# Aggregated bias: one matmul for the whole batch, a DRAM round trip and a broadcast DMA per chunk, replacing the per-chunk outer product on GpSimd and ones-matmul on TensorE

A Trainium2 kernel in raw Bass, reviewed for correctness before it was run.

## The reference

~~~python
import numpy as np
import jax
import jax.numpy as jnp
def _softmax(x, axis=-1):
    return jax.nn.softmax(x, axis=axis)
def _gelu(x):
    return jax.nn.gelu(x, approximate=True)
def _silu(x):
    return jax.nn.silu(x)
def _sigmoid(x):
    return jax.nn.sigmoid(x)
def _layernorm(x, axis=-1, eps=1e-05):
    m = jnp.mean(x, axis=axis, keepdims=True)
    v = jnp.var(x, axis=axis, keepdims=True)
    return (x - m) / jnp.sqrt(v + eps)
def _scatter_add(tgt, idx, src, axis=0):
    return tgt.at[idx].add(src)
def _segment_sum(src, seg, n):
    return jax.ops.segment_sum(src, seg, n)
kernel_name = 'mk_adaln_ffn_d1_seqx_r4_18b7fc'
def setup_inputs(seed: int=0):
    np.random.seed(seed)
    _w = jnp.asarray
    def _rec_inputs():
        import jax
        import jax.numpy as jnp
        _rk = jax.random.key(seed)
        x = -0.000125 + 0.9999 * jax.random.normal(jax.random.fold_in(_rk, 1), (64, 64, 1024), jnp.float32)
        _lenS = 64 - jax.random.randint(jax.random.fold_in(_rk, 7), (64,), 0, max(1, 64 // 4) + 1, jnp.int32)
        _lenS2 = 64 - jax.random.randint(jax.random.fold_in(_rk, 8), (64,), 0, max(1, 64 // 4) + 1, jnp.int32)
        cond_128 = 0.0061147 + 1.02565 * jax.random.normal(jax.random.fold_in(_rk, 11), (64, 128), jnp.float32)
        return (x, cond_128)
    x, cond_128 = _rec_inputs()
    def _L0_cond_setup():
        import jax, jax.numpy as jnp
        import numpy as np
        K = 8
        T = 1.0
        D_EMBD = 128
        IN_C = 64
        OUT_C = 64
        BS = 32
        H = 1024
        HID = 128
        key = jax.random.key(seed)
        ks = jax.random.split(key, 10)
        s = lambda fan_in: 1.0 / np.sqrt(fan_in)
        return {'x': jax.random.normal(ks[0], (BS, IN_C, H), dtype=jnp.float32), 'embedding': jax.random.normal(ks[1], (BS, D_EMBD), dtype=jnp.float32), 'W0': jax.random.normal(ks[2], (D_EMBD, HID), dtype=jnp.float32) * s(D_EMBD), 'b0': jnp.zeros((HID,), dtype=jnp.float32), 'W1': jax.random.normal(ks[3], (HID, HID), dtype=jnp.float32) * s(HID), 'b1': jnp.zeros((HID,), dtype=jnp.float32), 'W2': jax.random.normal(ks[4], (HID, K), dtype=jnp.float32) * s(HID), 'b2': jnp.zeros((K,), dtype=jnp.float32), 'weight': jax.random.normal(ks[5], (K, OUT_C, IN_C, 1), dtype=jnp.float32) * s(IN_C), 'bias_k': jax.random.normal(ks[6], (K, OUT_C), dtype=jnp.float32) * 0.1}
    _L0_cond_all = _L0_cond_setup()
    _L0_cond_in = {k: v for k, v in _L0_cond_all.items() if k in ('W0', 'b0', 'W1', 'b1', 'W2', 'b2', 'weight', 'bias_k')}
    del _L0_cond_all
    def _L0_ffn_setup():
        import jax, jax.numpy as jnp
        import numpy as np
        EPS = 1e-05
        def _bitlinear(x, w):
            scale = jnp.mean(jnp.abs(w))
            q = jnp.round(jnp.clip(w / (scale + EPS), -1.0, 1.0))
            deq = q * scale
            return x @ deq.T
        key = jax.random.key(seed)
        k1, k2, k3, k4 = jax.random.split(key, 4)
        B, S, H, I = (4, 512, 1024, 2752)
        return {'hidden_states': jax.random.normal(k1, (B, S, H), dtype=jnp.float32), 'w_gate': jax.random.normal(k2, (I, H), dtype=jnp.float32) * 0.02, 'w_up': jax.random.normal(k3, (I, H), dtype=jnp.float32) * 0.02, 'w_down': jax.random.normal(k4, (H, I), dtype=jnp.float32) * 0.02}
    _L0_ffn_all = _L0_ffn_setup()
    _L0_ffn_in = {k: v for k, v in _L0_ffn_all.items() if k in ('w_gate', 'w_up', 'w_down')}
    del _L0_ffn_all
    return {'x': x, 'cond_128': cond_128, 'L0_cond_W0': _L0_cond_in['W0'], 'L0_cond_b0': _L0_cond_in['b0'], 'L0_cond_W1': _L0_cond_in['W1'], 'L0_cond_b1': _L0_cond_in['b1'], 'L0_cond_W2': _L0_cond_in['W2'], 'L0_cond_b2': _L0_cond_in['b2'], 'L0_cond_weight': _L0_cond_in['weight'], 'L0_cond_bias_k': _L0_cond_in['bias_k'], 'L0_ffn_w_gate': _L0_ffn_in['w_gate'], 'L0_ffn_w_up': _L0_ffn_in['w_up'], 'L0_ffn_w_down': _L0_ffn_in['w_down']}
def reference(x, cond_128, L0_cond_W0, L0_cond_b0, L0_cond_W1, L0_cond_b1, L0_cond_W2, L0_cond_b2, L0_cond_weight, L0_cond_bias_k, L0_ffn_w_gate, L0_ffn_w_up, L0_ffn_w_down):
    import jax
    import jax.numpy as jnp
    def _L0_cond_ref(x, embedding, W0, b0, W1, b1, W2, b2, weight, bias_k):
        import jax, jax.numpy as jnp
        import numpy as np
        K = 8
        T = 1.0
        D_EMBD = 128
        IN_C = 64
        OUT_C = 64
        BS = 32
        H = 1024
        HID = 128
        h = jax.nn.gelu(embedding @ W0 + b0, approximate=False)
        h = jax.nn.gelu(h @ W1 + b1, approximate=False)
        att = jax.nn.softmax((h @ W2 + b2) / T, axis=-1)
        agg_w = jnp.einsum('bk,koi->boi', att, weight[..., 0])
        agg_b = att @ bias_k
        out = jnp.einsum('boi,bih->boh', agg_w, x) + agg_b[:, :, None]
        return out
    def _L0_ffn_ref(hidden_states, w_gate, w_up, w_down):
        import jax, jax.numpy as jnp
        import numpy as np
        EPS = 1e-05
        def _bitlinear(x, w):
            scale = jnp.mean(jnp.abs(w))
            q = jnp.round(jnp.clip(w / (scale + EPS), -1.0, 1.0))
            deq = q * scale
            return x @ deq.T
        gate = _bitlinear(hidden_states, w_gate)
        up = _bitlinear(hidden_states, w_up)
        inter = gate * up
        out = _bitlinear(inter, w_down)
        return out
    x = x + _L0_ffn_ref(_L0_cond_ref(x, cond_128, L0_cond_W0, L0_cond_b0, L0_cond_W1, L0_cond_b1, L0_cond_W2, L0_cond_b2, L0_cond_weight, L0_cond_bias_k), L0_ffn_w_gate, L0_ffn_w_up, L0_ffn_w_down)
    return x
_drawn_inputs = setup_inputs
def setup_inputs(seed=0):
    import zlib
    import numpy as np
    out = dict(_drawn_inputs(seed))
    spreads = {'L0_cond_b0': (0.0, 0.8), 'L0_cond_b1': (0.0, 2.0), 'L0_cond_b2': (0.0, 2.0)}
    factors = {'cond_128': 7.162,
     'L0_cond_W0': 6.831,
     'L0_cond_W1': 6.348,
     'L0_cond_W2': 6.016,
     'L0_cond_weight': 2.848,
     'L0_cond_bias_k': 8.0,
     'L0_ffn_w_gate': 2.936,
     'L0_ffn_w_up': 2.809,
     'L0_ffn_w_down': 2.813}
    for name, (base, spread) in spreads.items():
        noise = np.random.default_rng([zlib.crc32(name.encode()), seed]).standard_normal(out[name].shape)
        drawn = base * np.exp(spread * noise) if base else spread * noise
        out[name] = jnp.asarray(drawn.astype(out[name].dtype))
    for name, factor in factors.items():
        out[name] = (out[name] * factor).astype(out[name].dtype)
    return out
~~~

## The kernel before

This version passed the check below.

Parts that the change does not touch are left out, as marked.

~~~python
import concourse.bass as bass
from concourse import mybir
from contextlib import ExitStack
def adaln_ternary_ffn(nc: bass.Bass, x, cond, w0, b0, w1, b1, w2, b2, wk, bias_k, w_gate, w_up, w_down, out):
    f32, bf16, f16, f8, i32 = (mybir.dt.float32, mybir.dt.bfloat16, mybir.dt.float16,
                               mybir.dt.float8e4, mybir.dt.int32)
    ALU, ACT, AX = mybir.AluOpType, mybir.ActivationFunctionType, mybir.AxisListType
    P = 128
    B, C, H = x.shape
    F = w_gate.shape[0]
    NK = wk.shape[0]
    EPS = 1e-5
    TOK = 512
    NT = TOK // P
    NC = B * C // TOK
    BC = TOK // C
    KH = H // P
    FT = F // P
    FR = F - FT * P
    assert FR == 64 and C == 64
    GU = 2 * FT + 1
    UP = FT + 1
    HB = H // TOK
    DN = NT * HB
    OO = P // NK
    OG = C // OO
    CT = 1024
    DP = -(-F // CT)
    L1_LOG = 13
    PROD = 2.0 ** -15
    EXPONENT = 0x7F800000
    NG, ND = FT + 1, KH * DP
    NQ = 2 * NG + ND
# ... lines 34 to 42 left out
    SLOTS = ([("xr", t) for t in range(4)] + [("raw", 0)], [("wd", i) for i in range(5)],
# ... lines 44 to 51 left out
    HOLD = 9
# ... lines 53 to 61 left out
    SUM_DVE = (0, 1, 7, 10, 17, 21)
# ... lines 63 to 66 left out
    NM = 4
    SCD = 3
    HALF = TOK // 2
    KQ = KH // 2
    NPR = FT // 2
    NS = NPR + 1
    RING = 3
    BLK = KQ * P
    PART = 7 * BLK
    FIRST = 2
    A11, A21, A12, A22, S1, S2, S3, S4 = range(8)
    GRP = NPR // 2
    NCB = 2 * NPR + 1 + NPR
    OPERAND = {"P1": A11, "P6": S2, "P5": S1, "P2": A12, "P7": S3, "P4": A22, "P3": S4}
    SLOT = {"P1": 0, "P2": 1, "P4": 2, "P5": 3, "P6": 4, "P7": 5, "P3": 6}
    QUADS = ("P1", 0), ("P1", 1), ("P5", 0), ("P6", 0), ("P6", 1), ("P5", 1), ("P7", 0), ("P7", 1)
    DOWN = (QUADS + (("P4", 0), ("P4", 1), ("P3", 0), ("P2", 0), ("P2", 1), ("P3", 1)),
            QUADS + (("D", 0), ("D", 1), ("P4", 0), ("P4", 1), ("P3", 0), ("P2", 0), ("P2", 1), ("P3", 1)))
    ND2 = len(DOWN[0]) + len(DOWN[1])
    CHAIN = {"P1": "B", "P6": "B", "P7": "B", "P4": "B", "P2": "B", "P5": "C", "P3": "C", "D": "D"}
    AFTER = {"P6": "P1", "P7": "P6", "P4": "P7", "P2": "P4", "P3": "P5"}
    OUT = {"P1": (0, 0), "P2": (0, 0), "P6": (0, 1), "P3": (0, 1), "P4": (2, 0), "P7": (2, 1), "P5": (2, 1), "D": (2, 1)}
    BLOCK = {"P1": 0, "P6": 1, "P5": 2, "P2": 3, "P7": 4, "P4": 5, "P3": 6}
# ... lines 90 to 118 left out
    with ctx:
        def sb(name, shape, dt):
            return ctx.enter_context(nc.sbuf_tensor(name, shape, dt))
        def sem(name):
            return ctx.enter_context(nc.semaphore(name))
# ... lines 124 to 126 left out
        wdT = sb("wdT", [P, FT + 1, H], f8)
        inter = sb("inter", [P, FT, TOK], f32)
        inter_r = sb("inter_r", [P, TOK], f16)
        yp = sb("yp", [P, KH, 2, TOK], f16)
        ys = sb("ys", [P, KH, TOK], f32)
        xa = sb("xa", [P, NT, H], f32)
        xr = sb("xr", [P, NT, H], f32)
        aT = sb("aT", [P, B // 2, C], f32)
        ablk = sb("ablk", [P, NT, P], f32)
        bprod = sb("bprod", [NK, TOK], f32)
        bbc = sb("bbc", [P, TOK], f32)
        prod = sb("prod", [P, 2, TOK], f32)
        g_r = sb("g_r", [P, TOK], f32)
        hi_r = sb("hi_r", [P, TOK], f16)
        ab = sb("ab", [P, 2, TOK], bf16)
        l1 = sb("l1", [P, TOK], bf16)
        p2 = sb("p2", [P, TOK], f32)
        p2b = l1[0:1, :]
        scl = bbc
# ... lines 146 to 198 left out
        def agg_copy(h, g):
# ... lines 200 to 202 left out
            for e in range(2):
                nc.vector.tensor_copy(dst[e * C:(e + 1) * C, :, h * half:(h + 1) * half, g],
                                      src[e * C:(e + 1) * C, :, :, e]).then_inc(s_aggv, 1)
        def block_diagonal(eng, c, h):
            return eng.tensor_copy(ablk[h * C:(h + 1) * C, :, h * C:(h + 1) * C],
                                   aT[h * C:(h + 1) * C, bass.ds(c * NT, NT), :]).then_inc(s_ablk, 1)
        ps = [ctx.enter_context(nc.psum_tensor(f"ps{i}", [P, TOK], f32)) for i in range(8)]
        GUB, DNB, YB = ps[0:4], ps[4:6], ps[6:8]
        PB, PC, PA, WRB = (ps[0], ps[1]), (ps[2], ps[3]), ps[4], ps[5]
        DBANK = ({"B": (ps[5], ps[4]), "C": (ps[0], ps[2])},
                 {"B": (ps[1], ps[4]), "C": (ps[3], ps[5]), "D": (ps[0], ps[2])})
        wcomb = nc.dram_tensor("wcomb", [NS, 2, P, PART // 4], f32).ap()
        dcomb = nc.dram_tensor("dcomb", [NPR, P, PART // 4], f32).ap()
        wd_flat = wdT[:, :, :].rearrange("p a n -> p (a n)")
        it_flat = inter[:, :, :].rearrange("p a n -> p (a n)")
        wg_flat = wgT[:, :, :].rearrange("p a n -> p (a n)")
        wu_flat = wuT[:, :, :].rearrange("p a n -> p (a n)")
        msk_flat = msk[:, :, :].rearrange("p m n -> p (m n)")
        def ring(p, h, b, k):
            at = ((p % RING) * 2 + h) * PART + b * BLK + k * P
            return wg_flat[:, at:at + P]
        def stage(i):
            return (raw5[:, :].bitcast(f8), msk_flat)[i % 2][:, 0:PART]
# ... lines 226 to 243 left out
        PAIRW = PART * 2 // 4
# ... lines 245 to 290 left out
        s_thr = sem("s_thr")
        s_gt = sem("s_gt")
        s_gtv = sem("s_gtv")
        s_q = sem("s_q")
        s_t = sem("s_t")
        s_te = sem("s_te")
        s_x = sem("s_x")
        s_xr = sem("s_xr")
        s_ablk = sem("s_ablk")
        s_bprod = sem("s_bprod")
        s_bb = sem("s_bb")
        s_bbv = sem("s_bbv")
        s_y = sem("s_y")
        s_yv = sem("s_yv")
        s_abs = sem("s_abs")
        s_l1 = sem("s_l1")
        s_norm = sem("s_norm")
        s_pos = sem("s_pos")
        s_p2 = sem("s_p2")
        s_p2b = sem("s_p2b")
        s_scl = sem("s_scl")
        s_p2T = sem("s_p2T")
# ... lines 313 to 362 left out
        def _(sp):
# ... lines 364 to 369 left out
                              (wk_sb[:, :, 1, :], wk.rearrange("k (a g) i z -> (k a) g (i z)", g=OG))))}
            def load_x(c):
                sp.dma_start(xa[:, :, :], xt[bass.ds(c * NT, NT), :, :].rearrange("t p h -> p t h")).then_inc(s_x, 16)
            def store(c):
                for d in range(DN):
                    t, n = d // HB, d % HB
                    sp.wait_ge(s_o, DN * c + d + 1)
                    sp.dma_start(ot[c * NT + t, :, n * TOK:(n + 1) * TOK],
                                 xr[:, t, n * TOK:(n + 1) * TOK]).then_inc(s_st[t], 16)
            last_in = {}
            for e, (n, _, _, s) in enumerate(loads):
                if e in small:
                    for dst, src in small[e][1]:
                        sp.dma_start(dst, src).then_inc(small[e][0], 16)
                if e == 4:
                    load_x(0)
                if s in last_in:
                    n0, _, quant, _ = loads[last_in[s]]
                    if quant:
                        sp.wait_ge(s_q, n0 + 1)
                    else:
                        act, count = sum_count(summed.index(last_in[s]))
                        sp.wait_ge(s_sum_act if act else s_sum_dve, count)
                elif s[0] == "ys":
                    sp.wait_ge(s_yhi, KH)
                    sp.wait_ge(s_ylo, KH)
                last_in[s] = e
                sp.dma_start(raw(e), tiles[n][0]).then_inc(s_raw[s], 16)
            sp.wait_ge(s_xr, NT)
            sp.wait_ge(s_y, KH)
            load_x(1)
            store(0)
            def next_x(c):
                sp.wait_ge(s_xr, NT * c + NT)
                sp.wait_ge(s_y, KH * c + KH)
                load_x(c + 1)
            def ring_load(p):
                at = (p % RING) * 2 * PART
                if p < NPR:
                    dst = wg_flat[:, at:at + 2 * PART].bitcast(f32).rearrange("p (h n) -> p h n", h=2)
                    sp.dma_start(dst, wcomb[p].rearrange("h p n -> p h n")).then_inc(s_ring[p % RING], 16)
                else:
                    sp.dma_start(wg_flat[:, at:at + PART].bitcast(f32), wcomb[p, 0]).then_inc(s_ring[p % RING], 16)
            def next_pairs(c):
                for p, before in ((0, NPR - 1), (1, NPR), (2, NPR - 2)):
                    sp.wait_ge(s_m3, NS * (c - FIRST) + before + 1)
                    ring_load(p)
            def down_load(g):
                dst = wd_flat[:, 0:GRP * PART].bitcast(f32).rearrange("p (q n) -> p q n", q=GRP)
                sp.dma_start(dst, dcomb[g * GRP:(g + 1) * GRP].rearrange("q p n -> p q n")).then_inc(s_wd, 16)
            def pairs(c):
                for p in range(RING, NS):
                    sp.wait_ge(s_m3, NS * (c - FIRST) + p - RING + 1)
                    ring_load(p)
                    if p == 8:
                        sp.wait_ge(s_dn, DN * FIRST + ND2 * (c - FIRST) + len(DOWN[0]))
                        down_load(1)
            def store2(c):
                for d, (what, j) in enumerate(DOWN[1]):
                    if d >= len(QUADS):
                        t, n = OUT[what][0] + j, OUT[what][1]
                        sp.wait_ge(s_o, DN * FIRST + ND2 * (c - FIRST) + len(DOWN[0]) + d + 1)
                        sp.sem_inc(s_turn_sp, 1)
                        sp.dma_start(ot[c * NT + t, :, n * TOK:(n + 1) * TOK],
                                     xr[:, t, n * TOK:(n + 1) * TOK]).then_inc(s_st[t], 16)
            next_x(1)
            sp.wait_ge(s_gu, GU + FT)
            for i in range(2):
                sp.wait_ge(s_wst[i], 16 * ((NCB + 1 - i) // 2))
            for p in range(RING):
                ring_load(p)
            store(1)
            sp.wait_ge(s_dn, DN * FIRST)
            down_load(0)
            def chunk(c):
# ... lines 445 to 447 left out
                store2(c)
                sp.wait_ge(s_dn, DN * FIRST + ND2 * (c - FIRST) + ND2)
                down_load(0)
            chunk(FIRST)
# ... lines 452 to 455 left out
            for t in range(NT):
                sp.wait_ge(s_st[t], 16 * HB * NC)
        def raw_arrived(eng, e):
            s = loads[e][3]
            eng.wait_ge(s_raw[s], 16 * sum(x[3] == s for x in loads[:e + 1]))
        @block.gpsimd
        def _(pool):
            nc.gpsimd.memset(identb[:, :], 0.0).then_inc(s_ident0, 1)
            nc.gpsimd.memset(ident, 0.0).then_inc(s_ident0, 1)
            nc.gpsimd.memset(ones[:, :], 1.0)
            nc.gpsimd.memset(onesb[:, :], 1.0)
            nc.gpsimd.memset(wsum[:, :], 0.0)
            nc.gpsimd.memset(ablk[:, :, :], 0.0)
            pool.wait_ge(s_ident0, 2)
            for m in (ident, identb[:, :]):
                nc.gpsimd.affine_select(out=m, in_=m, compare_op=ALU.not_equal, fill=1.0, base=0,
                                        pattern=[[-1, P]], channel_multiplier=1).then_inc(s_ident, 1)
            def next_chunk(c):
                nc.gpsimd.tensor_tensor(
                    bprod[:, :].rearrange("k (b o) -> k b o", o=C),
                    attT[:, bass.ds(c * BC, BC)].unsqueeze(2).broadcast_to([NK, BC, C]),
                    biask[:, :].unsqueeze(1).broadcast_to([NK, BC, C]), ALU.mult).then_inc(s_bprod, 1)
                if isinstance(c, int) and c == 0:
                    return
                for h in range(2):
                    pool.wait_ge(s_bprod if h == 0 else s_ablk, c + 1 if h == 0 else 2 * c + 1)
                    pool.sem_inc(s_turn_pool, 1)
                    block_diagonal(nc.gpsimd, c, h)
            pool.wait_ge(s_cv, 8)
            pool.wait_ge(s_cond3, 48)
            next_chunk(0)
            pool.wait_ge(s_scl, 1)
            for k in range(SCD, KH):
                nc.gpsimd.tensor_tensor(ys[:, k, :], ys[:, k, :], scl[:, :], ALU.mult).then_inc(s_yscp, 1)
            for n in range(1, NQ, 2):
                m = min(n // NG, 2)
                raw_arrived(pool, q_load[n])
                pool.wait_ge(s_thr, m + 1)
                if n >= 4:
                    pool.wait_ge(s_q, n - 3)
                elif n == 3:
                    pool.wait_ge(s_ysc, SCD)
                    pool.wait_ge(s_yscp, KH - SCD)
                rows, cols = tiles[n][1:]
                nc.gpsimd.tensor_scalar(gts[n // 2 % 2][0:rows, 0:cols], raw(q_load[n]),
                                        thr[0:rows, m:m + 1], None, ALU.is_gt).then_inc(s_gt, 1)
            def chunk(c):
                pool.wait_ge(s_y, KH * c + KH)
                pool.wait_ge(s_bb, c + 1)
                next_chunk(c + 1)
            pool.wait_ge(s_aggv, 4 * OG)
            chunk(0)
            chunk(1)
            for i in range(NCB):
                pool.wait_ge(s_comb, i + 1)
                dst = wcomb[i // 2, i % 2] if i <= 2 * NPR else dcomb[i - 2 * NPR - 1]
                nc.gpsimd.dma_start(dst, stage(i).bitcast(f32)).then_inc(s_wst[i % 2], 16)
            with pool.Fori(2, NC - 1) as c:
                chunk(c)
        @block.tensor
        def _(pe):
            def mm(o, l, r, start=True, stop=True):
                return nc.tensor.matmul(o, l, r, start=start, stop=stop)
            pe.wait_ge(s_ident, 2)
            pe.wait_ge(s_cond, 48)
            nc.tensor.transpose(ps[0][:, 0:B], cond_sb, ident[0:B, 0:B]).then_inc(s_pe, 1)
            pe.wait_ge(s_cv, 1)
            mm(ps[1][:, 0:B], w0_sb, condT).then_inc(s_pe, 1)
            pe.wait_ge(s_ca, 1)
            pe.wait_ge(s_cond2, 64)
            mm(ps[2][:, 0:B], w1_sb, h1).then_inc(s_pe, 1)
            pe.wait_ge(s_ca, 2)
            mm(ps[3][0:B, 0:NK], h2, w2_sb).then_inc(s_pe, 1)
            pe.wait_ge(s_cv, 6)
            nc.tensor.transpose(ps[4][0:NK, 0:B], att, ident[0:B, 0:B]).then_inc(s_pe, 1)
            pe.wait_ge(s_cv, 7)
            nc.tensor.transpose(ps[5][:, 0:B], attr, ident[0:B, 0:B]).then_inc(s_pe, 1)
            pe.wait_ge(s_cv, 11)
            pe.wait_ge(s_cond3, 48)
            def agg_w(h, g):
                if h:
                    pe.wait_ge(s_aggv, 2 * (g + 1))
                mm(ps[g][:, :], wk_sb[:, g, :, :].rearrange("p d i -> p (d i)"),
                   attd[:, h, :, :].rearrange("p o b -> p (o b)")).then_inc(s_agg, 1)
            for g in range(OG):
                agg_w(0, g)
            def agg_b(c):
                pe.wait_ge(s_bprod, c + 1)
                if not (isinstance(c, int) and c == 0):
                    pe.wait_ge(s_p2v, c)
                mm(YB[1][:, :], ones[0:NK, :], bprod[:, :]).then_inc(s_bb, 1)
            def conv(c, k):
                if k == 0:
                    pe.wait_ge(s_x, 16 * (c + 1))
                    pe.wait_ge(s_ablk, 2 * (c + 1))
                if k == 1:
                    pe.wait_ge(s_bbv, c + 1)
                if k >= 2:
                    pe.wait_ge(s_yv, KH * c + k - 1)
                for t in range(NT):
                    last = mm(YB[k % 2][:, t * P:(t + 1) * P], xa[:, t, k * P:(k + 1) * P], ablk[:, t, :])
                last.then_inc(s_y, 1)
            def norms(c):
                pe.wait_ge(s_l1, KH * (c + 1))
                mm(YB[0][:, :], onesb[:, :], l1[:, :]).then_inc(s_norm, 1)
            def norms_T(c):
                pe.wait_ge(s_p2b, c + 1)
# ... lines 563 to 565 left out
            def total(m):
                pe.wait_ge(s_tot, m + 1)
                pe.wait_ge(s_sum_act, sum(on_act[:(NG, 2 * NG, NQ)[m]]))
                if m == 0:
                    pe.wait_ge(s_pos, 1)
                else:
                    pe.wait_ge(s_mean, m)
                mm(YB[0][:, 0:1], ones[:, :], tot[:, m:m + 1]).then_inc(s_totm, 1)
            def transpose(n):
                rows, cols = tiles[n][1:]
                pe.wait_ge(s_q, n + 1)
                if n >= 2:
                    pe.wait_ge(s_te, n - 1)
# ... lines 579 to 700 left out
            def down_group(c, g, more):
                n, done = NS * (c - FIRST), DN * FIRST + ND2 * (c - FIRST) + g * len(DOWN[0])
                for d, (what, j) in enumerate(DOWN[g]):
# ... lines 704 to 720 left out
                    elif what == "D":
                        pe.wait_ge(s_c12 if j else s_i21, n + NS)
                        if j == 0:
                            pe.wait_ge(s_ulo, UP * FIRST + 2 * (c - FIRST) + 2)
                    waited(c)
                    if what == "D":
# ... lines 727 to 741 left out
                    if more and g and d == 4:
                        norms_T(c + 1)
            def downs(c, more):
                for d in range(DN):
                    down(c, d)
                    if more and d == 0:
                        norms(c + 1)
                    if more and d == 1:
                        norms_T(c + 1)
            agg_b(0)
            for k in range(KH):
                conv(0, k)
                if k % 2:
                    agg_w(1, k // 2)
            norms(0)
            norms_T(0)
            total(0)
            for what, n in order0:
                if what == "T" and n != 1:
# ... lines 761 to 763 left out
                elif what == "G":
                    if n == 0:
                        pe.wait_ge(s_te, 1)
                    else:
                        pe.wait_ge(s_te, n + 1)
                    group(0, n)
                elif what == "U":
                    pe.wait_ge(s_te, NG + n + 1)
                    group(0, FT + n)
                    if n == UP - 3:
                        agg_b(1)
            for k in range(KH):
                conv(1, k)
            downs(0, True)
            def chunk(c, more):
                for j in range(GU):
                    group(c, j)
                    if more and j == UP + 9:
                        agg_b(c + 1)
                    if more and j - UP - 11 in range(KH):
                        conv(c + 1, j - UP - 11)
                downs(c, more)
            chunk(1, True)
            def pairs(c, more):
                for p in range(NS):
                    if p == GRP + 1:
                        down_group(c, 0, more)
                    product(c, p, "P1")
                    product(c, p, "P2")
                    if p:
                        product(c, p - 1, "P4")
                    if more and p == 1:
                        agg_b(c + 1)
                    if more and p - 2 in range(KH):
                        conv(c + 1, p - 2)
                    product(c, p, "P6")
                    product(c, p, "P5")
                    if p:
                        product(c, p - 1, "P3")
                    product(c, p, "P7")
                if more:
                    norms(c + 1)
# ... lines 806 to 814 left out
        def _(act):
# ... lines 816 to 822 left out
            def hi_y(c, k):
                if isinstance(c, int) and c == 0 and k >= SCD:
                    act.wait_ge(s_yscp, k - SCD + 1)
                else:
                    act.wait_ge(s_ysc, KH * c + k + 1 - (0 if isinstance(c, int) and c == 0 else KH - SCD))
                nc.scalar.copy(yp[:, k, 0, :], ys[:, k, :]).then_inc(s_yhi, 1)
            def residual(c, t):
                act.wait_ge(s_x, 16 * (c + 1))
                if isinstance(c, int) and c == 0:
                    act.wait_ge(s_q, 1 + max(n for n, e in q_load.items() if loads[e][3] == ("xr", t)))
                else:
                    act.wait_ge(s_st[t], 16 * HB * c)
                nc.scalar.copy(xr[:, t, :], xa[:, t, :]).then_inc(s_xr, 1)
            def raw_sum(i):
                e = summed[i]
                n = loads[e][0]
# ... lines 839 to 845 left out
                dst = junk[:, a % 2 * CT:(a % 2 + 1) * CT] if i < NG else g_r[:, :].bitcast(bf16)
                nc.scalar.activation(dst[0:rows, 0:tiles[n][2]], raw(e), ACT.Abs,
                                     accum_out=wsum[0:rows, col:col + 1]).then_inc(s_sum_act, 1)
            act.wait_ge(s_pe, 2)
            nc.scalar.activation(h1, ps[1][:, 0:B], ACT.Gelu, bias=b0_sb).then_inc(s_ca, 1)
            act.wait_ge(s_pe, 3)
            nc.scalar.activation(h2, ps[2][:, 0:B], ACT.Gelu, bias=b1_sb).then_inc(s_ca, 1)
            act.wait_ge(s_cv, 3)
            nc.scalar.activation(ex, lg, ACT.Exp, bias=nmx, accum_out=esum).then_inc(s_ca, 1)
            for n in (2, 3):
                raw_sum(n)
            def copy_T(n):
                act.wait_ge(s_t, n + 1)
                bank = ps8[4 + n % 2]
                pairs = bank[:, 0:KH * P].rearrange("p (q f i) -> p i q f", f=P, i=2)
                def blocks(dst):
                    return dst.rearrange("p (i q) f -> p i q f", i=2)
                if n < 2 * NG:
                    f = hidden(n)
                    if f < FT:
# ... lines 866 to 868 left out
                    rows = tiles[n][1]
                    nc.scalar.copy(blocks(dst), pairs[:, :, :, 0:rows], saturate=False).then_inc(s_te, 1)
                    return
                r, m = divmod(n - 2 * NG, DP)
# ... lines 873 to 889 left out
            def gate(c, f):
# ... lines 891 to 893 left out
                if isinstance(c, int) and c == 0:
                    for n, e in q_load.items():
                        if loads[e][3] == ("inter", f // 2):
                            act.wait_ge(s_q, n + 1)
                nc.scalar.copy(inter[:, f, :], GUB[f % 4][:, :]).then_inc(s_gv, 1)
            def up(c, u):
# ... lines 900 to 1008 left out
        def _(dve):
            V = nc.vector
            def raw_sum(i):
                e = summed[i]
                n = loads[e][0]
# ... lines 1014 to 1017 left out
            dve.wait_ge(s_pe, 1)
            V.tensor_copy(condT, ps[0][:, 0:B]).then_inc(s_cv, 1)
            dve.wait_ge(s_pe, 4)
            V.tensor_tensor(lg, ps[3][0:B, 0:NK], b2_sb, ALU.add).then_inc(s_cv, 1)
            dve.wait_ge(s_cv, 2)
            V.tensor_reduce(nmx, lg, AX.X, ALU.max, negate=True).then_inc(s_cv, 1)
            dve.wait_ge(s_ca, 3)
            V.reciprocal(rsum, esum).then_inc(s_cv, 1)
            dve.wait_ge(s_cv, 4)
            V.tensor_scalar(att, ex, rsum, None, ALU.mult).then_inc(s_cv, 1)
            V.tensor_reduce(mask, ident.rearrange("p (k o) -> p o k", o=OO), AX.X, ALU.add).then_inc(s_cv, 1)
            dve.wait_ge(s_cv, 5)
            V.tensor_copy(attr.rearrange("b (k o) -> b k o", o=OO),
                          att.unsqueeze(2).broadcast_to([B, NK, OO])).then_inc(s_cv, 1)
            dve.wait_ge(s_pe, 5)
            V.tensor_copy(attT[:, :], ps[4][0:NK, 0:B]).then_inc(s_cv, 1)
            dve.wait_ge(s_pe, 6)
            V.tensor_copy(attrT, ps[5][:, 0:B]).then_inc(s_cv, 1)
            dve.wait_ge(s_cv, 9)
            for h in range(2):
                V.tensor_tensor(attd[:, h, :, :],
                                attrT[:, h * B // 2:(h + 1) * B // 2].unsqueeze(1).broadcast_to([P, OO, B // 2]),
                                mask.unsqueeze(2).broadcast_to([P, OO, B // 2]), ALU.mult).then_inc(s_cv, 1)
            for g in range(OG):
                dve.wait_ge(s_agg, g + 1)
                agg_copy(0, g)
                if g < 2:
                    raw_sum(g)
            dve.wait_ge(s_aggv, 2 * OG)
            for h in range(2):
                block_diagonal(V, 0, h)
            def agg_b(c):
                dve.wait_ge(s_bb, c + 1)
                V.tensor_copy(bbc[:, :], YB[1][:, :]).then_inc(s_bbv, 1)
            def conv(c, k):
                dve.wait_ge(s_y, KH * c + k + 1)
                if k == 0:
                    dve.wait_ge(s_bbv, c + 1)
                    if not (isinstance(c, int) and c == 0):
                        dve.wait_ge(s_yhi, KH * c)
                        dve.wait_ge(s_ylo, KH * c)
                V.tensor_tensor(ys[:, k, :], YB[k % 2][:, :], bbc[:, :], ALU.add).then_inc(s_yv, 1)
                if k >= 1:
                    add_l1(c, k - 1)
                if k == KH - 1:
                    add_l1(c, k)
            def add_l1(c, k):
# ... lines 1065 to 1072 left out
            def scales(c):
                dve.wait_ge(s_norm, c + 1)
                V.tensor_scalar(p2[:, :], YB[0][:, :], 2.0 ** -60, None, ALU.max).then_inc(s_pos, 1)
                dve.wait_ge(s_pos, c + 1)
                V.tensor_scalar(p2[:, :].bitcast(i32), p2[:, :].bitcast(i32), EXPONENT, None,
                                ALU.bitwise_and).then_inc(s_p2, 1)
                dve.wait_ge(s_p2, c + 1)
                V.tensor_scalar(scl[:, :].bitcast(i32), p2[:, :].bitcast(i32), -1.0,
                                float((2 * 127 + L1_LOG) << 23), ALU.mult, ALU.add).then_inc(s_scl, 1)
                V.tensor_copy(p2b[:, :], p2[0:1, :]).then_inc(s_p2b, 1)
                dve.wait_ge(s_scl, c + 1)
            def scale_y(c, k):
                V.tensor_tensor(ys[:, k, :], ys[:, k, :], scl[:, :], ALU.mult).then_inc(s_ysc, 1)
            def split_y(c, k):
                dve.wait_ge(s_yhi, KH * c + k + 1)
                V.tensor_tensor(yp[:, k, 1, :], ys[:, k, :], yp[:, k, 0, :], ALU.subtract).then_inc(s_ylo, 1)
            def out_scales(c):
                dve.wait_ge(s_p2T, c + 1)
                V.tensor_copy(p2t[:, :], YB[1][:, 0:NT]).then_inc(s_p2v, 1)
            def out_scales2(c):
                dve.wait_ge(s_p2v, c + 1)
                dve.wait_ge(s_kk, 3)
                V.scalar_tensor_tensor(osc[:, :], p2t[:, :], kk[:, 2:3], p2t[:, :],
# ... lines 1096 to 1127 left out
            def weight_scales():
                V.tensor_scalar(kk[:, 0:1], mean[:, 0:1], -(2.0 ** -(2 * L1_LOG)) / PROD, None, ALU.mult).then_inc(s_kk, 1)
                dve.wait_ge(s_kk, 1)
                V.tensor_tensor(kk[:, 1:2], kk[:, 0:1], mean[:, 1:2], ALU.mult).then_inc(s_kk, 1)
                dve.wait_ge(s_kk, 2)
                V.tensor_tensor(kk[:, 2:3], kk[:, 1:2], mean[:, 2:3], ALU.mult).then_inc(s_kk, 1)
            def product(c, u):
                dve.wait_ge(s_gu, GU * c + FT + u + 1)
                if u >= 2:
                    dve.wait_ge(s_uhi, UP * c + u - 1)
                    dve.wait_ge(s_ulo, UP * c + u - 1)
                elif not (isinstance(c, int) and c == 0):
                    dve.wait_ge(s_uhi, UP * c)
                    dve.wait_ge(s_ulo, UP * c)
                bank = GUB[(FT + u) % 4]
                if u == 0:
                    dve.wait_ge(s_gr, c + 1)
                    V.scalar_tensor_tensor(prod[C:P, 0, :], bank[C:P, :], PROD, g_r[C:P, :],
                                           ALU.mult, ALU.mult).then_inc(s_uv, 1)
                else:
                    dve.wait_ge(s_gv, FT * c + u)
                    V.scalar_tensor_tensor(prod[:, u % 2, :], bank[:, :], PROD, inter[:, u - 1, :],
                                           ALU.mult, ALU.mult).then_inc(s_uv, 1)
            def split(c, u):
                if u == 0:
                    dve.wait_ge(s_hir, c + 1)
                    dve.wait_ge(s_uhi, UP * c + 1)
                    if not (isinstance(c, int) and c == 0):
                        dve.wait_ge(s_dn, DN * c)
                    V.tensor_tensor(inter_r[C:P, :], prod[C:P, 0, :], hi_r[C:P, :], ALU.subtract).then_inc(s_ulo, 1)
                else:
                    dve.wait_ge(s_uhi, UP * c + u + 1)
                    V.tensor_tensor(part(u - 1, 1), prod[:, u % 2, :], part(u - 1, 0),
                                    ALU.subtract).then_inc(s_ulo, 1)
            def output(c, d):
                t, n = d // HB, d % HB
                dve.wait_ge(s_dn, DN * c + d + 1)
                if n == 0:
                    dve.wait_ge(s_xr, NT * c + t + 1)
                cols = slice(n * TOK, (n + 1) * TOK)
                V.scalar_tensor_tensor(xr[:, t, cols], DNB[d % 2][:, :], osc[:, t:t + 1], xr[:, t, cols],
                                       ALU.mult, ALU.add).then_inc(s_o, 1)
            agg_b(0)
            for k in range(KH):
                conv(0, k)
                if k in (2, 4, 6, 7):
                    g = (k - 1) // 2
                    dve.wait_ge(s_agg, OG + g + 1)
                    agg_copy(1, g)
                if k in (3, 5):
                    raw_sum(7 if k == 3 else 10)
            scales(0)
# ... lines 1180 to 1195 left out
            for what, n in order0:
# ... lines 1197 to 1199 left out
                    raw_sum(n)
                if what == "M":
                    partition_sums(n, (NG, ND)[n - 1])
                if what == "W":
                    threshold(n)
                    quantise(n * NG)
                if what == "Q":
                    quantise(n)
                if what == "U":
                    if n == UP - 2:
                        agg_b(1)
                    product(0, n)
                    if n >= 1:
                        split(0, n - 1)
                    if n == UP // 2:
                        weight_scales()
                        out_scales2(0)
            conv(1, 0)
            split(0, UP - 1)
            for k in range(1, KH):
                conv(1, k)
            def combine(i):
# ... lines 1222 to 1230 left out
                if i < 2:
                    dve.wait_ge(s_te, NQ)
                else:
                    dve.wait_ge(s_wst[i % 2], 16 * (i // 2))
# ... lines 1235 to 1245 left out
            def sum_quarter(c, s):
                if s == S1:
                    dve.wait_ge(s_ysc, KH * c + SCD)
                    dve.wait_ge(s_ulo, UP * FIRST + 2 * (c - FIRST))
                    V.tensor_tensor(quarter(S1), quarter(A21), quarter(A22), ALU.add).then_inc(s_sy, 1)
                elif s == S3:
# ... lines 1252 to 1299 left out
            def chunk(c, more):
                for i in range(DN - 1, NCB - 3):
                    combine(i)
                for u in range(UP):
                    if u in (1, 4, 7):
                        combine(NCB - 3 + u // 3)
                    product(c, u)
                    if u >= 1:
                        split(c, u - 1)
                    if more and u == 11:
                        agg_b(c + 1)
                    if more and u - 12 in range(KH):
                        conv(c + 1, u - 12)
                split(c, UP - 1)
                outputs(c, more)
            chunk(1, True)
            g, u = slice(0, HALF), slice(HALF, TOK)
            def width(p):
                return TOK if p < NPR else HALF
            def later(c):
# ... lines 1320 to 1331 left out
            def i11(c, p):
# ... lines 1333 to 1339 left out
                else:
                    dve.wait_ge(s_comb, NCB)
                V.scalar_tensor_tensor(a_block(p, A11), rr[:, u], PROD, rr[:, g], ALU.mult, ALU.mult).then_inc(s_i11, 1)
            def c22(c, p):
                n, w = NS * (c - FIRST) + p, width(p)
# ... lines 1345 to 1449 left out
            def pairs(c, more):
                for p in range(NS):
# ... lines 1452 to 1460 left out
                            output2(c, 0, d)
                    if p < NPR:
                        c11(c, p)
                        i11(c, p)
                    if p:
                        i21(c, p - 1)
                        sums3(c, p - 1)
                    if p == NPR:
                        c11(c, p)
                    if more and p == 1:
                        agg_b(c + 1)
                    if more and p - 2 in range(KH):
                        conv(c + 1, p - 2)
                    if p:
                        c12(c, p - 1)
                        i12(c, p - 1)
                        sum4(c, p - 1)
                tail(c, more)
            pairs(FIRST, True)
            with dve.Fori(FIRST + 1, NC - 1) as c:
                pairs(c, True)
            pairs(NC - 1, False)
_INS = ['x', 'cond_128', 'L0_cond_W0', 'L0_cond_b0', 'L0_cond_W1', 'L0_cond_b1', 'L0_cond_W2', 'L0_cond_b2',
        'L0_cond_weight', 'L0_cond_bias_k', 'L0_ffn_w_gate', 'L0_ffn_w_up', 'L0_ffn_w_down']
_OUTS = [((64, 64, 1024), 'float32')]
def kernel(**inputs):
# ... lines 1487 to 1492 left out
    for name in _INS:
        a = _np.ascontiguousarray(inputs[name])
        arrays[f"in_{name}_dram"] = a
        args.append(nc.dram_tensor(f"in_{name}_dram", a.shape, _mybir.dt.from_np(a.dtype), kind="ExternalInput").ap())
    for i, (shape, dtype) in enumerate(_OUTS):
        dt = _mybir.dt.from_np(_np.dtype(dtype))
        args.append(nc.dram_tensor(f"out_{i}_dram", shape, dt, kind="ExternalOutput").ap())
# ... lines 1500 to 1503 left out
~~~

## The change

The per-sample bias `att @ bias_k` does not depend on the chunk, so the new version computes all 64 x 64 values once with a single matmul of `attT` and `biask`. ScalarE copies the result to `biasb` and SP stores it to a small DRAM tensor, `biasd`. For each chunk SP then loads the 512 values it needs, broadcast over 128 partitions, straight into `bbc`. This takes a GpSimd multiply, a TensorE matmul and a VectorE PSUM copy out of every chunk and leaves one DMA in their place.

~~~diff
--- before.py
+++ after.py
@@ -132,9 +132,9 @@
         xa = sb("xa", [P, NT, H], f32)
         xr = sb("xr", [P, NT, H], f32)
         aT = sb("aT", [P, B // 2, C], f32)
         ablk = sb("ablk", [P, NT, P], f32)
-        bprod = sb("bprod", [NK, TOK], f32)
+        biasb = sb("biasb", [B, C], f32)
         bbc = sb("bbc", [P, TOK], f32)
         prod = sb("prod", [P, 2, TOK], f32)
         g_r = sb("g_r", [P, TOK], f32)
         hi_r = sb("hi_r", [P, TOK], f16)
@@ -212,8 +212,9 @@
         DBANK = ({"B": (ps[5], ps[4]), "C": (ps[0], ps[2])},
                  {"B": (ps[1], ps[4]), "C": (ps[3], ps[5]), "D": (ps[0], ps[2])})
         wcomb = nc.dram_tensor("wcomb", [NS, 2, P, PART // 4], f32).ap()
         dcomb = nc.dram_tensor("dcomb", [NPR, P, PART // 4], f32).ap()
+        biasd = nc.dram_tensor("biasd", [B, C], f32).ap()
         wd_flat = wdT[:, :, :].rearrange("p a n -> p (a n)")
         it_flat = inter[:, :, :].rearrange("p a n -> p (a n)")
         wg_flat = wgT[:, :, :].rearrange("p a n -> p (a n)")
         wu_flat = wuT[:, :, :].rearrange("p a n -> p (a n)")
@@ -296,11 +297,12 @@
         s_te = sem("s_te")
         s_x = sem("s_x")
         s_xr = sem("s_xr")
         s_ablk = sem("s_ablk")
-        s_bprod = sem("s_bprod")
         s_bb = sem("s_bb")
         s_bbv = sem("s_bbv")
+        s_bst = sem("s_bst")
+        s_bias = sem("s_bias")
         s_y = sem("s_y")
         s_yv = sem("s_yv")
         s_abs = sem("s_abs")
         s_l1 = sem("s_l1")
@@ -375,8 +377,11 @@
                     t, n = d // HB, d % HB
                     sp.wait_ge(s_o, DN * c + d + 1)
                     sp.dma_start(ot[c * NT + t, :, n * TOK:(n + 1) * TOK],
                                  xr[:, t, n * TOK:(n + 1) * TOK]).then_inc(s_st[t], 16)
+            def load_bias(c):
+                src = biasd[bass.ds(c * BC, BC), :].rearrange("b o -> (b o)").unsqueeze(0).broadcast_to([P, TOK])
+                sp.dma_start(bbc[:, :], src).then_inc(s_bias, 16)
             last_in = {}
             for e, (n, _, _, s) in enumerate(loads):
                 if e in small:
                     for dst, src in small[e][1]:
@@ -394,16 +399,25 @@
                     sp.wait_ge(s_yhi, KH)
                     sp.wait_ge(s_ylo, KH)
                 last_in[s] = e
                 sp.dma_start(raw(e), tiles[n][0]).then_inc(s_raw[s], 16)
+                if e == NG - 1:
+                    sp.wait_ge(s_bbv, 1)
+                    sp.dma_start(biasd, biasb[:, :]).then_inc(s_bst, 16)
+                    sp.wait_ge(s_bst, 16)
+                    load_bias(0)
             sp.wait_ge(s_xr, NT)
             sp.wait_ge(s_y, KH)
             load_x(1)
+            sp.wait_ge(s_q, NQ)
+            load_bias(1)
             store(0)
             def next_x(c):
                 sp.wait_ge(s_xr, NT * c + NT)
                 sp.wait_ge(s_y, KH * c + KH)
                 load_x(c + 1)
+                sp.wait_ge(s_ysc, KH * c + SCD)
+                load_bias(c + 1)
             def ring_load(p):
                 at = (p % RING) * 2 * PART
                 if p < NPR:
                     dst = wg_flat[:, at:at + 2 * PART].bitcast(f32).rearrange("p (h n) -> p h n", h=2)
@@ -470,21 +484,13 @@
             for m in (ident, identb[:, :]):
                 nc.gpsimd.affine_select(out=m, in_=m, compare_op=ALU.not_equal, fill=1.0, base=0,
                                         pattern=[[-1, P]], channel_multiplier=1).then_inc(s_ident, 1)
             def next_chunk(c):
-                nc.gpsimd.tensor_tensor(
-                    bprod[:, :].rearrange("k (b o) -> k b o", o=C),
-                    attT[:, bass.ds(c * BC, BC)].unsqueeze(2).broadcast_to([NK, BC, C]),
-                    biask[:, :].unsqueeze(1).broadcast_to([NK, BC, C]), ALU.mult).then_inc(s_bprod, 1)
-                if isinstance(c, int) and c == 0:
-                    return
                 for h in range(2):
-                    pool.wait_ge(s_bprod if h == 0 else s_ablk, c + 1 if h == 0 else 2 * c + 1)
-                    pool.sem_inc(s_turn_pool, 1)
+                    if h:
+                        pool.wait_ge(s_ablk, 2 * c + 1)
+                        pool.sem_inc(s_turn_pool, 1)
                     block_diagonal(nc.gpsimd, c, h)
-            pool.wait_ge(s_cv, 8)
-            pool.wait_ge(s_cond3, 48)
-            next_chunk(0)
             pool.wait_ge(s_scl, 1)
             for k in range(SCD, KH):
                 nc.gpsimd.tensor_tensor(ys[:, k, :], ys[:, k, :], scl[:, :], ALU.mult).then_inc(s_yscp, 1)
             for n in range(1, NQ, 2):
@@ -500,9 +506,8 @@
                 nc.gpsimd.tensor_scalar(gts[n // 2 % 2][0:rows, 0:cols], raw(q_load[n]),
                                         thr[0:rows, m:m + 1], None, ALU.is_gt).then_inc(s_gt, 1)
             def chunk(c):
                 pool.wait_ge(s_y, KH * c + KH)
-                pool.wait_ge(s_bb, c + 1)
                 next_chunk(c + 1)
             pool.wait_ge(s_aggv, 4 * OG)
             chunk(0)
             chunk(1)
@@ -529,28 +534,25 @@
             pe.wait_ge(s_cv, 6)
             nc.tensor.transpose(ps[4][0:NK, 0:B], att, ident[0:B, 0:B]).then_inc(s_pe, 1)
             pe.wait_ge(s_cv, 7)
             nc.tensor.transpose(ps[5][:, 0:B], attr, ident[0:B, 0:B]).then_inc(s_pe, 1)
+            pe.wait_ge(s_cond3, 48)
+            pe.wait_ge(s_cv, 8)
+            mm(ps[6][0:B, 0:C], attT[:, :], biask[:, :]).then_inc(s_bb, 1)
             pe.wait_ge(s_cv, 11)
-            pe.wait_ge(s_cond3, 48)
             def agg_w(h, g):
                 if h:
                     pe.wait_ge(s_aggv, 2 * (g + 1))
                 mm(ps[g][:, :], wk_sb[:, g, :, :].rearrange("p d i -> p (d i)"),
                    attd[:, h, :, :].rearrange("p o b -> p (o b)")).then_inc(s_agg, 1)
             for g in range(OG):
                 agg_w(0, g)
-            def agg_b(c):
-                pe.wait_ge(s_bprod, c + 1)
-                if not (isinstance(c, int) and c == 0):
-                    pe.wait_ge(s_p2v, c)
-                mm(YB[1][:, :], ones[0:NK, :], bprod[:, :]).then_inc(s_bb, 1)
             def conv(c, k):
                 if k == 0:
                     pe.wait_ge(s_x, 16 * (c + 1))
                     pe.wait_ge(s_ablk, 2 * (c + 1))
-                if k == 1:
-                    pe.wait_ge(s_bbv, c + 1)
+                if k == 1 and not (isinstance(c, int) and c == 0):
+                    pe.wait_ge(s_p2v, c)
                 if k >= 2:
                     pe.wait_ge(s_yv, KH * c + k - 1)
                 for t in range(NT):
                     last = mm(YB[k % 2][:, t * P:(t + 1) * P], xa[:, t, k * P:(k + 1) * P], ablk[:, t, :])
@@ -747,9 +749,8 @@
                     if more and d == 0:
                         norms(c + 1)
                     if more and d == 1:
                         norms_T(c + 1)
-            agg_b(0)
             for k in range(KH):
                 conv(0, k)
                 if k % 2:
                     agg_w(1, k // 2)
@@ -769,18 +770,14 @@
                     group(0, n)
                 elif what == "U":
                     pe.wait_ge(s_te, NG + n + 1)
                     group(0, FT + n)
-                    if n == UP - 3:
-                        agg_b(1)
             for k in range(KH):
                 conv(1, k)
             downs(0, True)
             def chunk(c, more):
                 for j in range(GU):
                     group(c, j)
-                    if more and j == UP + 9:
-                        agg_b(c + 1)
                     if more and j - UP - 11 in range(KH):
                         conv(c + 1, j - UP - 11)
                 downs(c, more)
             chunk(1, True)
@@ -791,10 +788,8 @@
                     product(c, p, "P1")
                     product(c, p, "P2")
                     if p:
                         product(c, p - 1, "P4")
-                    if more and p == 1:
-                        agg_b(c + 1)
                     if more and p - 2 in range(KH):
                         conv(c + 1, p - 2)
                     product(c, p, "P6")
                     product(c, p, "P5")
@@ -851,10 +846,12 @@
             act.wait_ge(s_pe, 3)
             nc.scalar.activation(h2, ps[2][:, 0:B], ACT.Gelu, bias=b1_sb).then_inc(s_ca, 1)
             act.wait_ge(s_cv, 3)
             nc.scalar.activation(ex, lg, ACT.Exp, bias=nmx, accum_out=esum).then_inc(s_ca, 1)
-            for n in (2, 3):
-                raw_sum(n)
+            raw_sum(2)
+            act.wait_ge(s_bb, 1)
+            nc.scalar.copy(biasb[:, :], ps[6][0:B, 0:C]).then_inc(s_bbv, 1)
+            raw_sum(3)
             def copy_T(n):
                 act.wait_ge(s_t, n + 1)
                 bank = ps8[4 + n % 2]
                 pairs = bank[:, 0:KH * P].rearrange("p (q f i) -> p i q f", f=P, i=2)
@@ -1045,15 +1042,12 @@
                     raw_sum(g)
             dve.wait_ge(s_aggv, 2 * OG)
             for h in range(2):
                 block_diagonal(V, 0, h)
-            def agg_b(c):
-                dve.wait_ge(s_bb, c + 1)
-                V.tensor_copy(bbc[:, :], YB[1][:, :]).then_inc(s_bbv, 1)
             def conv(c, k):
                 dve.wait_ge(s_y, KH * c + k + 1)
                 if k == 0:
-                    dve.wait_ge(s_bbv, c + 1)
+                    dve.wait_ge(s_bias, 16 * (c + 1))
                     if not (isinstance(c, int) and c == 0):
                         dve.wait_ge(s_yhi, KH * c)
                         dve.wait_ge(s_ylo, KH * c)
                 V.tensor_tensor(ys[:, k, :], YB[k % 2][:, :], bbc[:, :], ALU.add).then_inc(s_yv, 1)
@@ -1166,9 +1160,8 @@
                     dve.wait_ge(s_xr, NT * c + t + 1)
                 cols = slice(n * TOK, (n + 1) * TOK)
                 V.scalar_tensor_tensor(xr[:, t, cols], DNB[d % 2][:, :], osc[:, t:t + 1], xr[:, t, cols],
                                        ALU.mult, ALU.add).then_inc(s_o, 1)
-            agg_b(0)
             for k in range(KH):
                 conv(0, k)
                 if k in (2, 4, 6, 7):
                     g = (k - 1) // 2
@@ -1205,10 +1198,8 @@
                     quantise(n * NG)
                 if what == "Q":
                     quantise(n)
                 if what == "U":
-                    if n == UP - 2:
-                        agg_b(1)
                     product(0, n)
                     if n >= 1:
                         split(0, n - 1)
                     if n == UP // 2:
@@ -1305,10 +1296,8 @@
                         combine(NCB - 3 + u // 3)
                     product(c, u)
                     if u >= 1:
                         split(c, u - 1)
-                    if more and u == 11:
-                        agg_b(c + 1)
                     if more and u - 12 in range(KH):
                         conv(c + 1, u - 12)
                 split(c, UP - 1)
                 outputs(c, more)
@@ -1466,10 +1455,8 @@
                         i21(c, p - 1)
                         sums3(c, p - 1)
                     if p == NPR:
                         c11(c, p)
-                    if more and p == 1:
-                        agg_b(c + 1)
                     if more and p - 2 in range(KH):
                         conv(c + 1, p - 2)
                     if p:
                         c12(c, p - 1)
~~~

## The check

The check is the build for the chip, then a run in the instruction-level simulator with its race detector on. The run must end, and the outputs must be finite and agree with the reference within bounds. The ways it can end:

A. it passes
B. a data race: two accesses to the same memory (SBUF, PSUM or DRAM) that nothing orders, a PSUM bank conflict among them
C. a semaphore race: a wait that different increments can meet, or an increment or clear that is not ordered with a wait and can change what the wait sees
D. deadlock or hang: instructions wait on each other for ever, whether the build finds the cycle, the simulator stops, or the run times out
E. NaN or inf turns up in an output or on the way
F. wrong values: finite, but they differ from the reference by more than the check allows
G. a read of memory that was never written or still holds another tile's data, or an access out of bounds
H. the build refuses the kernel: no space, an operand or instruction that the hardware rules do not allow, or a check of the builder such as low-precision accumulation
I. the chip stops the program with an error

## The review, before the run

**PSUM bank ps[6] at start-up (least trusted).** The new matmul writes `ps[6][0:B, 0:C]`, and ScalarE reads it with `nc.scalar.copy(biasb[:, :], ps[6][0:B, 0:C])`. But `YB = ps[6:8]`, so ps[6] is `YB[0]`, the bank `conv(0, 0)` writes. Its first matmul (t = 0) covers all 128 partitions and columns 0 to 127, which contain every byte of the bias result.

TensorE's own writes are in program order. The question is what holds `conv(0, 0)` until ScalarE has read.
- `conv` at k == 0 waits only for `s_x` >= 16 and `s_ablk` >= 2.
- `s_x` comes from `load_x(0)`, issued at e == 4. That is long before SP's own `sp.wait_ge(s_bbv, 1)` at e == NG - 1 = 21.
- `s_ablk` comes from VectorE's `block_diagonal(V, 0, h)`. VectorE gets there through `s_agg`, `s_aggv` and its own `raw_sum(0)` and `raw_sum(1)`.
- VectorE's last wait on ScalarE before that is `dve.wait_ge(s_ca, 3)`, the Exp. ScalarE's copy comes after the Exp, behind `raw_sum(2)` and `s_bb`.

No chain therefore leads from the copy to `conv(0, 0)`. In the old code `if k == 1: pe.wait_ge(s_bbv, c + 1)` protected the bias bank, which was then `YB[1]`. The change moves the result to `YB[0]` and drops TensorE's only wait on `s_bbv`. The new k == 1 wait on `s_p2v` skips chunk 0 and concerns `YB[1]`. The first TensorE wait that implies the copy is `s_yv` at k == 2, reached through `s_bias`, which is too late.

In time the copy probably finishes first, because four aggregation matmuls, their copies and two sums stand in between. But no semaphore says so. The Trainium skill's PSUM page makes a TensorE write against a ScalarE access of one bank and quadrant a collision, and here even the bytes overlap. A detector that follows semaphores should report it.

**bbc, which is also `scl`.**
- `load_bias(1)` waits for `s_q` >= NQ. GpSimd's chunk-0 readers of `scl` reach SP through `s_yscp`, GpSimd's threshold op at n = 3, `s_gt` and `quantise`, assuming the elided `quantise` waits on `s_gt`.
- For c >= 1, `s_ysc` stands at SCD + KH*c = 8c + 3 after chunk c's scaling, which is exactly the wait in `next_x`.
- VectorE's reader waits for `s_bias` >= 16*(c + 1), with one load in flight at a time. Safe.

**biasb and biasd.** `s_bbv` orders the copy before the store, and `s_bst` >= 16 orders the store before every load. Safe.

**YB[1].** `conv(c, 1)` waits for `s_p2v` >= c, so the previous chunk's `p2t` copy is done. Safe.

**ablk.** GpSimd waits for `s_y` = 8(c + 1) before overwriting it; the dropped `s_bprod` wait protected only `bprod`. `sem_inc(s_turn_pool, 1)` now runs once per chunk instead of twice. No visible wait uses that semaphore.

**Deadlock.** SP now stops at e = 21 for `s_bbv`, and VectorE's `conv(0, 0)` needs the bias issued after that stop. If any load with e <= 21 waited on a "ys" slot or on VectorE sums 7 or 10, a cycle would close. The slot table is partly elided, so some doubt remains. In later chunks the `s_ysc` wait is met before that chunk's pairs begin.

**Shapes and numerics.** `attT` [8, 64] against `biask` [8, 64] gives [64, 64] in fp32. Eight rows of 64 flatten to 512, which matches the (b o) order of the conv columns. Slices end at row 64. `biasb` is smaller than `bprod`. Rounding is no worse than before.

**Build.** The second register-addressed DMA in `next_x` follows a wait without the `sem_inc` that `store2` uses. The `load_x` just above it has the same form, so this is a small risk.

Chances: A 15%, B 70%, C 2%, D 7%, E 1%, F 1%, G 1%, H 3%, I 0%.
Forecast: B.

## The result

The version failed with a data race.

~~~text
PsumBankConflict: PSUM bank conflict (core 0): PE WRITE(ps6) and the earlier Activation READ(ps6) both use PSUM bank 6, partitions 0-31, and nothing orders them: the earlier instruction is Activation instruction #5 and engine PE is only synchronized with Activation instructions through #3. Two engines may not access one 2048-byte PSUM bank within the same 32-partition quadrant at the same time, reads included and whether or not their bytes overlap (here partitions 0-63 on Activation and 0-127 on PE): the bank is one single-ported RAM per partition and the hardware does not arbitrate. On trn2 the NEFF runs to completion and NRT reports TRAINIUM_NC_ERROR_TYPE_PSUM_COLLISION (NRT_EXEC_COMPLETED_WITH_ERR, code 1004), a colliding read can return corrupted data and a colliding Activation or DVE write is mostly dropped; measured for every pairing of a PE write, an Activation read or write and a DVE read or write in one block, clean across quadrants and across banks. Order the two with a semaphore wait, or put them on different banks. (neuron-cc's scheduler fences such pairs, in a pass concourse does not run; Tile serializes the accesses to each PSUM bank.)
Prior Instruction I-8962 : ACT TensorCopy wait:S[s_bb]>=1 out=[dt.float32@biasb_set:[[64, 64], [1, 64]]] in=[dt.float32@ps6_set:[[512, 64], [1, 64]]]  update:S[s_bbv]++1
Current Instruction I-833 :  PE Matmult wait:S[s_ablk]>=2 out=[dt.float32@ps6_set:[[512, 128], [1, 128]]] in=[dt.float32@ablk_set:[[512, 128], [1, 128]], dt.float32@xa_set:[[4096, 128], [1, 128]]] start_tensor_calc=True stop_tensor_calc=True tile_size=(128, 128) tile_position=(0, 0) 
~~~

## The repair

A later version passed the same check. Against the failing version:

~~~diff
--- before.py
+++ after.py
@@ -544,18 +544,20 @@
                     pe.wait_ge(s_aggv, 2 * (g + 1))
                 mm(ps[g][:, :], wk_sb[:, g, :, :].rearrange("p d i -> p (d i)"),
                    attd[:, h, :, :].rearrange("p o b -> p (o b)")).then_inc(s_agg, 1)
             for g in range(OG):
                 agg_w(0, g)
             def conv(c, k):
                 if k == 0:
                     pe.wait_ge(s_x, 16 * (c + 1))
                     pe.wait_ge(s_ablk, 2 * (c + 1))
+                if k == 0 and isinstance(c, int) and c == 0:
+                    pe.wait_ge(s_bbv, 1)
                 if k == 1 and not (isinstance(c, int) and c == 0):
                     pe.wait_ge(s_p2v, c)
                 if k >= 2:
                     pe.wait_ge(s_yv, KH * c + k - 1)
                 for t in range(NT):
                     last = mm(YB[k % 2][:, t * P:(t + 1) * P], xa[:, t, k * P:(k + 1) * P], ablk[:, t, :])
                 last.then_inc(s_y, 1)
             def norms(c):
                 pe.wait_ge(s_l1, KH * (c + 1))
~~~

## Why

The fault is one missing wait on PSUM bank 6. The new start-up code runs `mm(ps[6][0:B, 0:C], attT[:, :], biask[:, :]).then_inc(s_bb, 1)` on TensorE. ScalarE then reads the result with `nc.scalar.copy(biasb[:, :], ps[6][0:B, 0:C]).then_inc(s_bbv, 1)`. Because `YB = ps[6:8]`, bank 6 is also `YB[0]`, the bank that `conv(0, 0)` writes with its first matmul.

The two printed instructions are exactly this pair. The earlier one is an ACT copy that waits for `S[s_bb]>=1`, reads `ps6` over 64 x 64 elements and increments `s_bbv`. The later one is a PE matmul from `xa` and `ablk` into `ps6` that waits for `S[s_ablk]>=2`. That is the wait `conv` places before its first matmul when c is 0 and k is 0.

The order that TensorE can rely on is as follows.
1. `conv(0, 0)` waits for `s_x` >= 16 and `s_ablk` >= 2.
2. `s_x` follows `load_x(0)`, which SP issues at e == 4, ahead of SP's `sp.wait_ge(s_bbv, 1)` at e == 21.
3. `s_ablk` is raised by `block_diagonal(V, 0, h)` on VectorE. The last visible VectorE wait on ScalarE before it is `dve.wait_ge(s_ca, 3)`, the Exp.
4. On ScalarE the Exp is followed by `raw_sum(2)`, the wait on `s_bb`, and only then the copy.

Counted from one, ScalarE's instructions are the two Gelus, the Exp, one activation for `raw_sum(2)`, and the copy. The Exp is then #3 and the copy #5. This agrees with the message that PE "is only synchronized with Activation instructions through #3". The count assumes that the lines left out at the start of the ScalarE program and inside `raw_sum` issue no further instruction.

In the old code the bias was in `YB[1]`, and TensorE waited for its reader with `if k == 1:` and `pe.wait_ge(s_bbv, c + 1)`. The change put the bias in `YB[0]`, moved its reader to ScalarE and deleted that wait. The new wait at k == 1 is on `s_p2v`, skips chunk 0 and concerns a different reader. The first later TensorE wait that implies the copy is `s_yv` >= 1 at k == 2. It is reached through `s_bbv`, the store, `s_bias` and VectorE's `conv(0, 0)`, after bank 6 has already been overwritten.

The repair adds `pe.wait_ge(s_bbv, 1)` before the first matmul of `conv(0, 0)`. In the code shown, the copy is the only instruction that increments `s_bbv`, and it does so once, on completion. The write therefore cannot start before the read is done, which cures the fault and does not merely silence the checker.

The wait adds no cycle. The copy needs `s_bb`, which TensorE raises earlier in its own program, and `raw_sum(2)`, whose load cannot depend on `conv`, since the repaired version would then hang. Later chunks need no such wait, because the bias matmul runs only once. The repaired version passed.

The rest of the change stands unaltered in the passing version and has nothing to do with the failure. That covers the `biasd` store, the broadcast loads into `bbc`, the `s_ysc` and `s_q` waits, the GpSimd turn count and the `s_p2v` wait.

Putting the bias in `YB[1]` without a wait would not have been enough by this reading. `conv(0, 1)` also starts before any wait that implies the copy (not run).

The message names the copy as the earlier access, but the evidence does not settle how the two instructions would fall in time on a chip. The message reports missing order and does not show a wrong value.

## On a chip

The harm on a chip would be real if the two overlap: the Trainium skill's PSUM page measures a TensorE write against a ScalarE read of one bank and quadrant as a `PSUM_COLLISION`, with status 1004 and mostly wrong data for the reader. By the code, a `conv(0, 0)` that ran ahead of the copy would also overwrite the bias itself, so every chunk would get wrong biases. Nothing shown tells whether real timing brings them together.

## The review in hindsight

The review named the bank, both instructions and the letter. The step that decided it was expanding the alias, "`YB = ps[6:8]`, so ps[6] is `YB[0]`". It then walked back through each wait in front of `conv(0, 0)` to the last ScalarE instruction that the wait implies. Its answer, the Exp, agrees with the tool's "through #3".

It also kept likely timing apart from guaranteed order: "In time the copy probably finishes first", but "no semaphore says so". The detector judged by the second.

The doubts it left open, a cycle through SP's stop at e == 21 and the second register-addressed DMA in `next_x`, did not come true. The repaired version keeps both places unchanged and passed.

## What to carry to other kernels

When a change moves a result to another PSUM bank or gives its reading to another engine, expand the bank's aliases and list the next writer of that bank. Then follow that writer's waits back to the last instruction of the reading engine that they imply; the read must be at or before it. When a wait is deleted along with the code it served, check whether the new code still needs it. A gap that probably keeps two accesses apart in time is not an order, and the PSUM page counts one engine's read against another engine's write in one bank and quadrant at the same time as a collision even where the bytes differ.
